# A change to a kernel

A Trainium2 kernel in raw Bass. Each change is traced through the code before it is run; then its result is given, and at the end why.

## The inputs

The reference program's inputs, by name, type and shape:

~~~text
x: float32 [32, 128, 128]
ctx_512: float32 [32, 128, 64]
g_xattn: float32 [1]
g_ffn: float32 [1]
L0_xattn_Wq: float32 [128, 1024]
L0_xattn_Wk: float32 [64, 1024]
L0_xattn_Wv: float32 [64, 1024]
L0_xattn_Wo: float32 [1024, 128]
L0_xattn_bo: float32 [128]
L0_ffn_gate_w: float32 [32, 128]
L0_ffn_gate_bias: float32 [32]
L0_ffn_expert_gate: float32 [32, 64, 128]
L0_ffn_expert_up: float32 [32, 64, 128]
L0_ffn_expert_down: float32 [32, 128, 64]
L0_ffn_shared_gate: float32 [128, 128]
L0_ffn_shared_up: float32 [128, 128]
L0_ffn_shared_down: float32 [128, 128]
~~~

## The kernel

This version passes the check below. Parts that the changes do not touch are left out, as marked.

~~~python
from contextlib import ExitStack
import concourse.bass as bass
from concourse import mybir
F32 = mybir.dt.float32
F32R = mybir.dt.float32r
BF16 = mybir.dt.bfloat16
I32 = mybir.dt.int32
ACT = mybir.ActivationFunctionType
ALU = mybir.AluOpType
AX_X = mybir.AxisListType.X
P = 128
NB = 32
D = 128
HEADS, HD, CD = 16, 64, 64
PAIRS = HEADS // 2
CB = 4
NCH = NB // CB
CT = CB * P
NE, EI = 32, 64
# ... lines 20 to 24 left out
WSTEP = WCOLS // NB
SCALE = float(HD) ** -0.5
# ... lines 27 to 38 left out
SLOTS = 6
# ... lines 40 to 50 left out
LATE = {NB - 2: 3, NB - 1: 12}
NORM_AT = {(8, 1): NB - 1}
def build(nc, x, ctx_nat, ctx_t, g_xattn, g_ffn, wq_t, wk_t, wv_t, wo, bo, router_t, router_bias, experts, out):
    with ExitStack() as stack:
        def sb(name, shape, dt=F32):
            return stack.enter_context(nc.sbuf_tensor(name, shape, dt))
        def sem(name):
            return stack.enter_context(nc.semaphore(name))
        def raw(ap):
            return ap.bitcast(F32)
        def flat(ap, n):
            return ap.rearrange({3: "p a b -> p (a b)", 4: "p a b c -> p (a b c)"}[n])
        x_sb = sb("x_sb", [P, NB, D])
# ... lines 64 to 71 left out
        wq_pair, wk_diag, wv_diag, wo_pair = (
# ... lines 73 to 79 left out
        a_hi = sb("a_hi", [P, PAIRS, P], F32R)
        a_lo = sb("a_lo", [P, PAIRS, P], F32R)
# ... lines 82 to 92 left out
        mean_var = sb("mean_var", [P, 2, NB, 2])
        mean_var_now = sb("mean_var_now", [P, CB, 2])
        ln_small = sb("ln_small", [P, 8, 2 * CB])
        rstd = sb("rstd", [P, 2, NB])
# ... lines 97 to 114 left out
        silu_low, risen = spare[:, 0:CB * NE], spare[:, CB * NE:2 * CB * NE]
        ln_large = spare[:, 0:8 * NB_SEAM].rearrange("p (k n) -> p k n", k=8)
        top_in_group = silu_low.rearrange("p (b g k) -> p b g k", b=CB, g=GROUPS)
        group_score = sb("group_score", [P, CB, GROUPS + 6])
        group_pick = sb("group_pick", [P, CB, 8])
        group_mask = sb("group_mask", [P, CB, GROUPS])
        masked = sb("masked", [P, CB, NE])
        expert_top = sb("expert_top", [P, CB, 8])
        expert_left = sb("expert_left", [P, CB, NE])
        weight = sb("weight", [P, CB, NE])
        weight_inv = sb("weight_inv", [P, CB])
        weight_rows = sb("weight_rows", [NE, CT])
        wbc = sb("wbc", [P, WBC_SLOTS, 2, CT])
        u_raw = (wbc[:, 0:2, :, :], wbc[:, 2:4, :, :], u_even, u_odd)
        rows_dram = nc.dram_tensor("rows_dram", (NCH, NE, CT), F32, kind="Internal").ap()
        inverse_dram = nc.dram_tensor("inverse_dram", (2, 2, 2 * CT), F32, kind="Internal").ap()
        bank = [stack.enter_context(nc.psum_tensor(f"bank{i}", [P, 512], F32)) for i in range(8)]
        scores_ps, ut_ps, small_ps = bank[0:2], bank[6], bank[7]
# ... lines 133 to 139 stand in the diff
        last_y_ps, last_out_ps = (y_ps[:, 0:CT // 2], route_ps[:, 0:CT // 2]), (misc_ps, gate_ps[1])
        x_in = [sem(f"x_in{n}") for n in range(NCH)]
        wqk_in = [sem("wqk_in0"), sem("wqk_in1")]
        wvo_in, small_in, router_in = sem("wvo_in"), sem("small_in"), sem("router_in")
        keys_in = [sem(f"keys_in{b}") for b in range(CB)]
        raw_in = [sem(f"raw_in{b}") for b in range(CB)]
        wraw_in = [sem("wraw_in0"), sem("wraw_in1")]
        maxrow_in = [sem("maxrow_in0"), sem("maxrow_in1")]
        result_free = sem("result_free")
        zeroed, const_step, const_ready = sem("zeroed"), sem("const_step"), sem("const_ready")
        neg_zeroed, neg_ready = sem("neg_zeroed"), sem("neg_ready")
        tanh_ready, bo_ready = sem("tanh_ready"), sem("bo_ready")
        fold_done, ahi_ready, alo_ready, c_ready = (
            sem("fold_done"), sem("ahi_ready"), sem("alo_ready"), sem("c_ready"))
        ln_step, xn_ready = [sem("ln_step"), sem("ln2_step")], sem("xn_ready")
        rstd_step, means_kept = [sem("rstd_step"), sem("rstd2_step")], sem("means_kept")
        newton_step = sem("newton_step")
        early_step, root_ready = sem("early_step"), sem("root_ready")
        xt_done, xhi_ready, xlo_ready = sem("xt_done"), sem("xhi_ready"), sem("xlo_ready")
        xt_begun, xhi_begun, xlo_begun = sem("xt_begun"), sem("xhi_begun"), sem("xlo_begun")
        g_done, ghi_ready, glo_ready = sem("g_done"), sem("ghi_ready"), sem("glo_ready")
# ... lines 161 to 189 left out
        def pairs_of(h):
            return slice(4 * h, 4 * h + 4)
        def rows(q):
            return slice(q * HD, q * HD + HD)
# ... lines 194 to 201 left out
        def halved(half):
            return slice(half * CT // 2, (half + 1) * CT // 2)
# ... lines 204 to 212 left out
        def rstd_level(seq, eng, which, n, batches, level):
# ... lines 214 to 219 left out
            if level == 0:
# ... lines 221 to 225 left out
                eng.tensor_scalar(w, variance, EPS, -0.5, ALU.add, ALU.mult).then_inc(stepped, 1)
# ... lines 227 to 230 left out
            elif level == 2:
                seq.wait_ge(stepped, base + 3)
                eng.tensor_scalar(first_guess, bits, GUESS_SCALE, None, ALU.mult).then_inc(stepped, 1)
            else:
                guesses = (first_guess, odd_guess, even_guess, rstd[:, which, batches])
                seq.wait_ge(stepped, base + level + 1)
                if newton_op == 0:
                    ins = eng.tensor_tensor(square, guesses[i], guesses[i], ALU.mult)
                elif newton_op == 1:
                    ins = eng.tensor_tensor(product, square, w, ALU.mult)
                elif eng is nc.vector:
                    ins = eng.scalar_tensor_tensor(guesses[i + 1], product, 1.5, guesses[i], ALU.add, ALU.mult)
                else:
                    eng.tensor_scalar(product, product, 1.5, None, ALU.add).then_inc(newton_step, 1)
                    seq.wait_ge(newton_step, i + 1)
                    ins = eng.tensor_tensor(guesses[i + 1], product, guesses[i], ALU.mult)
                ins.then_inc(stepped, 1)
# ... lines 248 to 251 left out
        def _(sp):
# ... lines 253 to 262 left out
            def load_max_row(t, parity, before):
                wait_first(maxt_ready, t + 1)
                wait_first(st_done, 4 * before + 4)
                for q in range(2):
                    sp.dma_start(raw(max_rows[q * HD:q * HD + 1, parity, :, :]),
                                 raw(max_t[q * PAIRS:(q + 1) * PAIRS, parity, :])).then_inc(maxrow_in[parity], 16)
# ... lines 269 to 284 left out
            def load_x(n):
                tiles = slice(CB * n, CB * n + CB)
                sp.dma_start(x_sb[:, tiles, :], x[:, tiles, :]).then_inc(x_in[n], 16)
            load_x(0)
            for h in range(2):
                sp.dma_start(wq_pair[:, pairs_of(h), :], wq_t[:, pairs_of(h), :]).then_inc(wqk_in[h], 16)
                if h == 0:
                    sp.wait_ge(zeroed, 1)
                for q in range(2):
                    load_diag(wk_diag, wk_t, q, pairs_of(h), wqk_in[h])
            load_raw(0, 0)
            sp.wait_ge(zeroed, 2)
            for q in range(2):
                load_diag(wv_diag, wv_t, q, slice(0, PAIRS), wvo_in)
            sp.dma_start(wo_pair, wo).then_inc(wvo_in, 16)
# ... lines 300 to 318 left out
            def attention(c, first, last):
                for b in range(CB):
                    t = CB * c + b
                    if not (first and b < 2) and not (last and b == CB - 1):
                        spread_inverse(t - 2, b % 2, 1)
                    if not (first and b == 0):
# ... lines 325 to 328 left out
                    if first and b == 0:
# ... lines 330 to 336 left out
                    if not (first and b == 0):
# ... lines 338 to 343 left out
                    if first:
# ... lines 345 to 362 left out
            def load_unit_1():
                wait_first(norm_ready, NB - 2)
# ... lines 365 to 376 left out
            def experts_of(c, first, last):
                for g in range(WBC_SLOTS, WBC_GROUPS):
                    if g == WBC_GROUPS - 1 and not first:
# ... lines 380 to 386 left out
            spread_sums(NB - 1, CB - 1)
# ... lines 388 to 391 left out
            store_inverse(NB - 1, (NB - 1) % 2)
            load_group(0, 2)
            for q in range(2):
                spread_inverse(NB - 1, (NB - 1) % 2, q)
# ... lines 396 to 398 left out
            for i in range(2):
                wait_first(result_ready, NCH + i)
                b = CB * (NCH - 1) + i * CB // 2
                sp.dma_start(out[:, b:b + CB // 2, :],
                             result[:, halved(i)].rearrange("p (b d) -> p b d", b=CB // 2)).then_inc(halves_out[i], 16)
# ... lines 404 to 407 left out
        def _(pool):
            nc.gpsimd.memset(wk_diag, 0.0).then_inc(zeroed, 1)
            nc.gpsimd.memset(wv_diag, 0.0).then_inc(zeroed, 1)
            nc.gpsimd.memset(ones_col[:], 1.0).then_inc(const_step, 1)
            nc.gpsimd.memset(ident[:], 0.0).then_inc(const_step, 1)
            nc.gpsimd.memset(raw(max_rows[:]), 0.0).then_inc(const_ready, 1)
# ... lines 414 to 419 left out
            def split_context(b, t, c):
# ... lines 421 to 423 left out
                nc.gpsimd.tensor_tensor(ctx_hi[:, b, :], ctx_raw[:, b, :], ones_col[:].broadcast_to([P, P]), ALU.mult)\
                    .then_inc(ctxhi_ready, 1)
                pool.wait_ge(ctxhi_ready, t + 1)
                nc.gpsimd.tensor_tensor(ctx_lo[:, b, :], ctx_raw[:, b, :], raw(ctx_hi[:, b, :]), ALU.subtract)\
                    .then_inc(ctx_ready, 1)
            def split_weights(slot, t, nth, contexts):
# ... lines 430 to 432 left out
                nc.gpsimd.tensor_tensor(w_hi[:, cols], w_raw[:, slot, :], ones_col[:].broadcast_to([P, WSTEP]),
                                        ALU.mult).then_inc(wsplit_hi, 1)
                pool.wait_ge(wsplit_hi, t + 1)
                nc.gpsimd.tensor_tensor(w_lo[:, cols], w_raw[:, slot, :], raw(w_hi[:, cols]), ALU.subtract)\
                    .then_inc(wsplit_ready, 1)
            def add_bias(t, c):
                pool.wait_ge(xn_ready, CB * (c + 1))
                tile = x_sb[:, bass.ds(t, 1), :].rearrange("p a d -> p (a d)")
                nc.gpsimd.tensor_tensor(tile, tile, bo_gated[:], ALU.add).then_inc(bias_added, 1)
            for b in range(CB):
                split_context(b, b, 0)
            pool.wait_ge(ctx_ready, CB)
            pool.wait_ge(const_ready, 5)
            def x2t_low(c, parity):
                pool.wait_ge(x2hi_ready, c + 1)
                nc.gpsimd.tensor_tensor(x2t_lo[:, parity, :], x2t[:], raw(x2t_hi[:, parity, :]), ALU.subtract)\
                    .then_inc(x2lo_ready, 1)
            def inverse_root(which, n, batches):
                for level in range(GUESS_LEVELS, RSTD_LEVELS):
                    rstd_level(pool, nc.gpsimd, which, n, batches, level)
            def attention(c, first, last):
                for b in range(CB):
                    t = CB * c + b
                    split_weights(b % 2, t, 2 * c + b // 2, NB if last else t + CB)
# ... lines 457 to 466 stand in the diff
                for u in range(UNITS - 2 if last else UNITS):
                    n = UNITS * c + u
                    pool.wait_ge(hidhi_ready, n + 1)
                    wait(pool, down_done, free_of(SLOTS, c, u))
                    nc.gpsimd.tensor_tensor(hid_lo[:, u % SLOTS, :], hid[:, u % HIDS, :], raw(hid_hi[:, u % SLOTS, :]),
                                            ALU.subtract).then_inc(hidlo_ready, 1)
                    if u == 4 and not last:
                        x2t_low(c + 1, 1 - parity)
            in_all_chunks(experts_low)
        @block.scalar
        def _(act):
            def xt_high(i):
                act.wait_ge(xt_done, i + 1)
                wait(act, g_done, 8 * i)
                nc.scalar.activation(xnt_hi[:], ut_ps[:], ACT.Copy).then_inc(xhi_ready, 1)
            def xt_high_half(half):
                act.wait_ge((xt_begun, xt_done)[half], 1)
                nc.scalar.activation(xnt_hi[:, halved(half)], xt_ps[half][:, halved(half)], ACT.Copy)\
                    .then_inc((xhi_begun, xhi_ready)[half], 1)
            def g_high(g, ring, banks=range(4), ps=g_ps):
                for j in banks:
                    act.wait_ge(g_done, 4 * g + j + 1)
                    wait(act, st_done, 8 * g - 8)
                    nc.scalar.activation(g_hi[:, ring, 2 * j:2 * j + 2, :],
                                         ps[j][:].rearrange("p (h n) -> p h n", h=2), ACT.Copy)\
                        .then_inc(ghi_ready, 1)
            def max_out(t, parity, loads_before):
                act.wait_ge(maxt_done, t + 1)
                wait(act, maxrow_in[parity], 32 * loads_before)
                nc.scalar.activation(max_t[:, parity, :], small_ps[0:HEADS, 0:P], ACT.Copy).then_inc(maxt_ready, 1)
            def u_out(t, slot, h):
                act.wait_ge(u_done, 4 * t + 2 + h)
                if h == 0 and (not isinstance(t, int) or t >= CB):
                    act.wait_ge(norm_ready, t - CB + 1)
                nc.scalar.activation(u_raw[slot][:, 0, h, :], u_ps[h][:], ACT.Copy).then_inc(u_ready, 2 - h)
            def sums_out(t, slot):
                act.wait_ge(u_done, 4 * t + 4)
                nc.scalar.activation(u_raw[slot][:, 1, 0, :], sums_ps[:], ACT.Copy).then_inc(u_ready, 1)
            def x2t_out(c, ps=misc_ps):
                act.wait_ge(xt_done, NCH + c + 1)
                wait(act, x2lo_ready, c)
                nc.scalar.activation(x2t[:], ps[:], ACT.Copy).then_inc(x2t_ready, 1)
            def x2t_high(c, parity):
                act.wait_ge(x2t_ready, c + 1)
                wait(act, up_done, UNITS * (c - 1))
                nc.scalar.activation(x2t_hi[:, parity, :], x2t[:], ACT.Copy).then_inc(x2hi_ready, 1)
            def sigmoid_high(c, ps=route_ps):
                act.wait_ge(logits_done, c + 1)
                nc.scalar.activation(ps[:, 3 * CB * NE:4 * CB * NE], ps[:, 0:CB * NE], ACT.Tanh, scale=0.5).then_inc(sig_ready, 1)
            def sigmoid_low(c, ps=route_ps):
# ... lines 517 to 533 stand in the diff
            act.wait_ge(small_in, 16 * 3)
# ... lines 535 to 543 stand in the diff
                                     early_ps[0][0][i][:].rearrange("p (h n) -> p h n", h=4),
                                     ACT.Copy, scale=tanh_g[:, 0:1]).then_inc(c_ready, 1)
            def exp_of(t, h, q):
                k = 2 * h + q
                act.wait_ge(st_done, 4 * t + k + 1)
                wait(act, u_done, 4 * t)
                nc.scalar.activation(probs_t[:, k, :, :], st_ps[h][q][:].rearrange("p (h n) -> p h n", h=4), ACT.Exp)\
                    .then_inc(exp_ready, 1)
            def attention(c, first, last):
                for b in range(CB):
                    t = CB * c + b
                    exp_of(t, 0, 0)
                    exp_of(t, 0, 1)
                    if first and b == 0:
                        max_out(1, 1, 0)
                    exp_of(t, 1, 0)
                    exp_of(t, 1, 1)
                    if b == 1 and not last:
                        xt_high(c + 1)
# ... lines 563 to 572 left out
                    if b % 2 == 1 and not last:
                        g_high(2 * c + 2 + b // 2, b // 2)
# ... lines 575 to 580 left out
            def weights_out(c, ps=misc_ps):
                act.wait_ge(wt_done, c + 1)
                wait(act, rows_out, 16 * c)
                nc.scalar.activation(weight_rows[:], ps[0:NE, :], ACT.Copy).then_inc(wt_ready, 1)
            in_chunks(act, attention)
            weights_out(0, y_ps)
            def hidden_high(c, u):
                act.wait_ge(hid_ready, UNITS * c + u + 1)
                wait(act, down_done, free_of(SLOTS, c, u))
                nc.scalar.activation(hid_hi[:, u % SLOTS, :], hid[:, u % HIDS, :], ACT.Copy).then_inc(hidhi_ready, 1)
            def y_out(c):
                act.wait_ge(down_done, UNITS * (c + 1))
                nc.scalar.activation(y_t, y_ps[:], ACT.Copy).then_inc(yt_ready, 1)
            def last_y_out(half):
                if half == 0:
# ... lines 596 to 598 left out
                nc.scalar.activation(y_t[:, halved(half)], last_y_ps[half], ACT.Copy).then_inc(yt_ready, 1)
            def experts_of(c, parity, first, last):
                for u in range(UNITS):
# ... lines 602 to 609 left out
                    elif not first:
                        hidden_high(c - 1, UNITS - 2 + u)
                    if u == LAG - 1 and not first:
                        y_out(c - 1)
                    if routed_at(c, u, 0) and not first:
# ... lines 615 to 629 left out
        def _(dve):
# ... lines 631 to 656 left out
            def apply(which, t, batches=range(CB)):
                for b in batches:
                    nc.vector.tensor_scalar(xn[:, b, :], tile_of(t + b),
                                            mean_var[:, which, bass.ds(t + b, 1), 0], rstd[:, which, bass.ds(t + b, 1)],
                                            ALU.subtract, ALU.mult).then_inc(xn_ready, 1)
# ... lines 662 to 669 left out
            def xt_low(i):
                dve.wait_ge(xhi_ready, i + 1)
                nc.vector.tensor_tensor(xnt_lo[:], ut_ps[:], raw(xnt_hi[:]), ALU.subtract).then_inc(xlo_ready, 1)
            def xt_low_half(half):
                dve.wait_ge((xhi_begun, xhi_ready)[half], 1)
                nc.vector.tensor_tensor(xnt_lo[:, halved(half)], xt_ps[half][:, halved(half)], raw(xnt_hi[:, halved(half)]),
                                        ALU.subtract).then_inc((xlo_begun, xlo_ready)[half], 1)
            def g_low(g, ring, banks=range(4), ps=g_ps):
                for j in banks:
                    dve.wait_ge(ghi_ready, 4 * g + j + 1)
                    nc.vector.tensor_tensor(g_lo[:, ring, 2 * j:2 * j + 2, :],
                                            ps[j][:].rearrange("p (h n) -> p h n", h=2),
                                            raw(g_hi[:, ring, 2 * j:2 * j + 2, :]), ALU.subtract)\
                        .then_inc(glo_ready, 1)
            def take_max(t, parity, h, q, ps=scores_ps):
                dve.wait_ge(smax_done, 4 * t + 2 * h + q + 1)
                wait(dve, maxt_done, t - 1)
                first = q * PAIRS + 4 * h
                nc.vector.tensor_reduce(row_max[:, parity, first:first + 4],
# ... lines 689 to 694 left out
            def normalise(t, slot):
# ... lines 696 to 698 left out
                nc.vector.tensor_tensor(u_t[:, slot % 2, :, :].rearrange("p i n -> p (i n)"),
                                        u_raw[slot][:, 0, :, :].rearrange("p h n -> p (h n)"),
                                        inverse_bc.rearrange("p h n -> p (h n)"), ALU.mult).then_inc(norm_ready, 1)
# ... lines 702 to 706 left out
            def step(ins):
                ins.then_inc(route_step, 1)
# ... lines 709 to 727 left out
            def sigmoid_high(c):
# ... lines 729 to 733 left out
                step(nc.vector.tensor_scalar(risen, quarter(3), 0.5, 0.5, ALU.mult, ALU.add))
            def sigmoid_low(c):
                so_far(c)
                step(nc.vector.tensor_tensor(quarter(1), silu_low, quarter(1), ALU.mult))
            def sigmoid_rise(c):
                so_far(c)
                step(nc.vector.tensor_tensor(risen, risen, quarter(1), ALU.subtract))
            def sigmoid_risen(c):
                so_far(c)
                step(nc.vector.scalar_tensor_tensor(risen, quarter(0), -1.0, risen, ALU.is_gt, ALU.mult))
# ... lines 744 to 773 left out
            def mask_experts(c):
                so_far(c)
                step(nc.vector.tensor_tensor(
                    flat(masked[:], 3).rearrange("p (b e) -> p b e", e=GE),
                    quarter(3).rearrange("p (b e) -> p b e", e=GE),
                    flat(group_mask[:], 3).unsqueeze(2).broadcast_to([P, CB * GROUPS, GE]), ALU.mult))
# ... lines 780 to 787 left out
            def picked_scores(c):
                so_far(c)
                step(nc.vector.scalar_tensor_tensor(quarter(0), flat(expert_left[:], 3), PICKED,
                                                    quarter(2), ALU.is_equal, ALU.mult))
# ... lines 792 to 800 left out
            def weights_of(c):
# ... lines 802 to 804 left out
                nc.vector.scalar_tensor_tensor(weight[:], by_tile(quarter(0)), ROUTED_SCALING,
                                               weight_inv[:].unsqueeze(2).broadcast_to([P, CB, NE]),
                                               ALU.mult, ALU.mult).then_inc(weight_ready, 1)
# ... lines 808 to 812 left out
                for level in route_levels[a:b]:
                    level(0)
            nc.vector.memset(c_pair[:, 0:4, :], 0.0).then_inc(warm_ready, 1)
            nc.vector.memset(raw(neg_ones[:]), 0.0).then_inc(neg_zeroed, 1)
            dve.wait_ge(neg_zeroed, 1)
            for q in range(2):
                nc.vector.memset(raw(neg_ones[q * HD:q * HD + 1, :]), -1.0).then_inc(neg_ready, 1)
            chunk_stats(0)
            variance = mean_var[:, 0, 0:CB, 1]
            nc.vector.tensor_scalar(early_v, variance, EPS, None, ALU.add).then_inc(early_step, 1)
            nc.vector.tensor_scalar(early_w, variance, EPS, -0.5, ALU.add, ALU.mult).then_inc(early_step, 1)
            dve.wait_ge(root_ready, 1)
            nc.vector.reciprocal(early_guess, early_root).then_inc(early_step, 1)
            dve.wait_ge(early_step, 3)
            nc.vector.tensor_tensor(early_square, early_guess, early_guess, ALU.mult).then_inc(early_step, 1)
            dve.wait_ge(early_step, 4)
            nc.vector.tensor_tensor(early_product, early_square, early_w, ALU.mult).then_inc(early_step, 1)
            dve.wait_ge(early_step, 5)
            nc.vector.scalar_tensor_tensor(rstd[:, 0, 0:CB], early_product, 1.5, early_guess, ALU.add, ALU.mult)\
# ... lines 832 to 849 stand in the diff
            g_low(1, 1, range(4), bank)
            chunk_stats_begin(1)
            for h in range(2):
                for q in range(2):
                    take_max(1, 1, h, q, early_ps[1][h])
            dve.wait_ge(router_in, 32)
            dve.wait_ge(const_ready, 5)
            chunk_stats_end(1)
            def take_maxima(t, parity, h):
                for q in range(2):
                    take_max(t, parity, h, q)
            def first_attention():
                for b in range(CB):
                    take_maxima(b + 2, b % 2, 0)
                    if b == 0:
                        for level in range(GUESS_LEVELS):
                            rstd_level(dve, nc.vector, 0, 1, slice(CB, 2 * CB), level)
                    else:
                        chunk_stats(STATS_AT[b][0])
                    take_maxima(b + 2, b % 2, 1)
                    if b == 0:
                        for level in range(GUESS_LEVELS, RSTD_LEVELS):
                            rstd_level(dve, nc.vector, 0, 1, slice(CB, 2 * CB), level)
# ... lines 873 to 876 left out
                    if b == CB - 1:
                        residual(0)
                        chunk_stats(STATS_AT[b][1])
                        for level in range(GUESS_LEVELS):
                            rstd_level(dve, nc.vector, 0, 2, slice(2 * CB, NB), level)
# ... lines 882 to 885 left out
                    if b % 2 == 1:
                        g_low(2 + b // 2, b // 2)
                    if b == 1:
                        chunk_stats(STATS_AT[1][2])
            def last_attention():
                for b in range(CB):
                    t = NB - CB + b
# ... lines 893 to 895 left out
                    if b == 0:
                        for level in range(GUESS_LEVELS):
                            rstd_level(dve, nc.vector, 1, 0, slice(0, NB_SEAM), level)
                    if b < 2:
                        take_maxima(t + 2, b, 1)
                    if b == 0:
                        for level in range(GUESS_LEVELS, RSTD_LEVELS):
                            rstd_level(dve, nc.vector, 1, 0, slice(0, NB_SEAM), level)
# ... lines 904 to 933 left out
            def steady_attention(c):
                for b in range(CB):
# ... lines 936 to 949 left out
                    if b % 2 == 1:
                        g_low(2 * c + 2 + b // 2, b // 2)
# ... lines 952 to 955 left out
            residual(NB - 3)
            normalise(NB - 2, CB - 2)
            invert(NB - 1, (NB - 1) % 2)
            def levels_at(c, parity, u, place, first, last):
                if first:
# ... lines 961 to 963 left out
                if first and place == 1:
# ... lines 965 to 967 left out
                if c == 1 and place == 1:
                    if u == 1:
                        for b in range(CB):
                            batch_stats(NB - CB + b, b)
                    if u == 2:
                        for b in range(CB):
                            batch_mean(NB - CB + b, b)
                        keep_means(NB - CB)
                    if 3 <= u < 3 + RSTD_LEVELS:
                        rstd_level(dve, nc.vector, 1, 1, slice(NB_SEAM, NB), u - 3)
# ... lines 978 to 983 left out
            def result_of(c, half=None):
                cols, batches = slice(0, CT), slice(CB * c, CB * c + CB)
                if half is not None:
                    cols, batches = halved(half), slice(CB * c + half * CB // 2, CB * c + (half + 1) * CB // 2)
                dve.wait_ge(y_done, c + 1 + (half or 0))
                dve.wait_ge(result_free, 16 * c + 16)
                nc.vector.scalar_tensor_tensor(
                    result[:, cols], (misc_ps if half is None else last_out_ps[half])[:, cols], tanh_g[:, 1:2],
                    x_sb[:, batches, :].rearrange("p b d -> p (b d)"), ALU.mult, ALU.add)\
                    .then_inc(result_ready, 1)
            def gate_up(c, u):
# ... lines 995 to 997 left out
                if u == 0:
                    wait(dve, hidlo_ready, free_of(HIDS, c, u))
                    nc.vector.tensor_tensor(hid[:, u % HIDS, :], silu_g[:, u % 2, :], up_ps[u % UPS][:], ALU.mult)\
                        .then_inc(hid_ready, 1)
                else:
                    nc.vector.tensor_tensor(up_ps[u % UPS][:], silu_g[:, u % 2, :], up_ps[u % UPS][:], ALU.mult)\
                        .then_inc(gated_ready, 1)
            def weigh_hidden(c, u):
# ... lines 1006 to 1012 left out
                nc.vector.tensor_tensor(hid[:, u % HIDS, :], up_ps[u % UPS][:], wbc[:, group % WBC_SLOTS, i, :],
                                        ALU.mult).then_inc(hid_ready, 1)
            def experts_of(c, parity, first, last):
                for u in range(UNITS):
                    if u == 0:
                        if not first:
                            weigh_hidden(c - 1, UNITS - 1)
                    gate_up(c, u)
                    levels_at(c, parity, u, 0, first, last)
                    if u > 1:
                        weigh_hidden(c, u - 1)
                    levels_at(c, parity, u, 1, first, last)
                    if u == X2_AT and c + 2 < NCH:
                        ln2_apply(c + 2, CB * (c + 2))
                    if u == 6 and not first:
# ... lines 1028 to 1030 left out
            for u in (UNITS - 2, UNITS - 1):
                dve.wait_ge(hidhi_ready, UNITS * (NCH - 1) + u + 1)
                nc.vector.tensor_tensor(hid_lo[:, u % SLOTS, :], hid[:, u % HIDS, :], raw(hid_hi[:, u % SLOTS, :]),
                                        ALU.subtract).then_inc(last_lo_ready, 1)
# ... lines 1035 to 1037 left out
        def _(pe):
            def split_product(ps, w, x, start=True, stop=True):
                (wh, wl), (xh, xl) = w, x
                nc.tensor.matmul(ps, wh, xh, start=start, stop=False)
                nc.tensor.matmul(ps, wl, xh, start=False, stop=False)
                return nc.tensor.matmul(ps, wh, xl, start=False, stop=stop)
            def transpose_norm(n, ps):
                pe.wait_ge(xn_ready, CB * n + CB)
                for i in range(CB):
                    ins = nc.tensor.transpose(ps[:, i * P:(i + 1) * P], xn[:, i, :], ident[:])
                ins.then_inc(xt_done, 1)
            def transpose_half(half):
                pe.wait_ge(xn_ready, 2 * half + 2)
                for i in range(2 * half, 2 * half + 2):
                    ins = nc.tensor.transpose(xt_ps[half][:, i * P:(i + 1) * P], xn[:, i, :], ident[:])
                ins.then_inc((xt_begun, xt_done)[half], 1)
            def g_project(ring, chunk, bank_free, banks=range(4), ps=bank):
                if bank_free is None:
                    pe.wait_ge(xlo_begun, 1)
                else:
                    pe.wait_ge(xlo_ready, chunk + 1)
                for j in banks:
# ... lines 1060 to 1067 stand in the diff
                        ins = split_product(ps[j][:, i * 2 * P:(i + 1) * 2 * P],
                                            (a_hi[:, p, :], a_lo[:, p, :]), (xnt_hi[:, cols], xnt_lo[:, cols]))
                    ins.then_inc(g_done, 1)
            def max_scores(t, b, nth, h, ps=scores_ps):
                pe.wait_ge(ghi_ready, 4 * nth + 2 * h + 2)
                if ps is scores_ps:
                    if b % 2 == 0 and h == 0:
                        pe.wait_ge(glo_ready, 4 * nth + 2)
                    wait(pe, max_ready, 4 * t - 2 if h == 0 and isinstance(t, int) and t == 2 else 4 * t + 2 * h)
                pe.wait_ge(ctx_ready, t + 1)
                cols = slice((b % 2) * P, (b % 2 + 1) * P)
                for i in range(4):
                    for q in range(2):
                        ins = nc.tensor.matmul(ps[q][:, i * P:(i + 1) * P],
                                               g_hi[rows(q), (b // 2) % 2, 4 * h + i, cols], ctx_hi[rows(q), b % CB, :],
                                               start=True, stop=True)
                        if i == 3:
                            ins.then_inc(smax_done, 1)
            def transpose_max(t, parity):
# ... lines 1087 to 1090 left out
            def scores(t, b, nth, h, loads, projections):
                if h == 0:
                    pe.wait_ge(maxrow_in[b % 2], 32 * loads)
                    pe.wait_ge(glo_ready, 4 * (nth if projections is None else projections - 1) + 4)
                wait(pe, u_ready, 4 * t + 2 * h - 2)
                cols = slice((b % 2) * P, (b % 2 + 1) * P)
# ... lines 1097 to 1108 left out
            def weigh(t, b, h, loads):
# ... lines 1110 to 1112 left out
                for q in range(2):
                    ins = nc.tensor.matmul(u_ps[h][rows(q), :], ctx_keys[:, b, :],
                                           probs_t[:, 2 * h + q, :, :].rearrange("p i n -> p (i n)"),
                                           start=True, stop=True)
                ins.then_inc(u_done, 2 - h)
            def sum_up():
                for q in range(2):
                    for h in range(2):
                        strip = slice((2 * q + h) * P // 4, (2 * q + h + 1) * P // 4)
                        ins = nc.tensor.matmul(sums_ps[strip, :], ones_sum[:],
                                               probs_t[:, 2 * h + q, :, :].rearrange("p i n -> p (i n)"),
                                               start=True, stop=True)
                ins.then_inc(u_done, 1)
            def route(c, ps):
                pe.wait_ge(x2t_ready, c + 1)
                for i in range(CB):
                    ins = nc.tensor.matmul(ps[:, i * NE:(i + 1) * NE], x2t[:, i * P:(i + 1) * P], router_w[:],
                                           start=True, stop=True)
                ins.then_inc(logits_done, 1)
            def transpose_weights(c, ps):
                pe.wait_ge(weight_ready, c + 1)
                for i in range(CB):
                    ins = nc.tensor.transpose(ps[0:NE, i * P:(i + 1) * P], weight[:, i, :], ident[:])
                ins.then_inc(wt_done, 1)
            def project_out(t, parity, maxima, ps=small_ps[:, D:2 * D]):
                pe.wait_ge(norm_ready, t + 1)
                pe.wait_ge(maxt_ready, maxima)
# ... lines 1140 to 1149 stand in the diff
                    nc.tensor.matmul(ps[:], weights[:, 0, :], weights[:, 0:4, :], start=True, stop=True)
# ... lines 1151 to 1173 stand in the diff
            def attention(c, first, last):
                for b in range(CB):
                    t = CB * c + b
                    nth = 2 * c + b // 2
                    projections = {0: 2 * c + 2, 2: None if last else 2 * c + 3}.get(b)
                    if first and b == 0:
                        scores(0, 0, 0, 0, 1, projections)
                        max_scores(2, 2, 1, 0)
                        pe.wait_ge(c_ready, 2)
                        transpose_max(1, 1)
                        scores(0, 0, 0, 1, 1, None)
                        max_scores(2, 2, 1, 1)
                    else:
                        if not (last and b >= 2):
                            max_scores(t + 2, b + 2, nth + 1, 0)
                        scores(t, b, nth, 0, nth + 1, projections)
                        scores(t, b, nth, 1, nth + 1, None)
                        if not (last and b >= 2):
                            max_scores(t + 2, b + 2, nth + 1, 1)
                    if b == 1:
                        transpose_norm(c + 1, ut_ps)
                    if last and b == CB - 1:
                        pe.wait_ge(max_ready, 4 * NB)
                        transpose_norm(c + 2, scores_ps[1])
                        pe.wait_ge(x2_ready, t - 3)
                    if not (first and b < 3):
                        project_out(t - 3, (b + 1) % 2, t + 1 if last and b == CB - 1 else t + 2)
                    weigh(t, b, 0, c + 1)
                    if not (last and b >= 2):
                        transpose_max(t + 2, b % 2)
                    if last and b == 1:
                        route(0, ut_ps)
                    if b % 2 == 1 and not last:
                        g_project(b // 2, c + 1, ((max_ready, 4 * (t + 2) + 3), (exp_ready, 4 * t + 1)), range(4), g_ps)
                    weigh(t, b, 1, c + 1)
                    sum_up()
            pe.wait_ge(neg_ready, 2)
            in_chunks(pe, attention)
# ... lines 1212 to 1218 stand in the diff
            x2_halves = [(x2t_hi[:, i, :], x2t_lo[:, i, :]) for i in range(2)]
            def down(c, u):
                n = UNITS * c + u
                if n >= UNITS * NCH - 2:
                    pe.wait_ge(last_lo_ready, n - (UNITS * NCH - 3))
                else:
                    pe.wait_ge(hidlo_ready, n + 1)
                if u == 0:
                    wait(pe, yt_ready, c)
                halves_of = [(slice(0, CT), y_ps[:])]
                if c == NCH - 1:
                    halves_of = [(halved(i), last_y_ps[i]) for i in range(2)]
                for i, (cols, ps) in enumerate(halves_of):
                    ins = split_product(ps, weight_halves(2, u), (hid_hi[:, u % SLOTS, cols], hid_lo[:, u % SLOTS, cols]),
                                        start=u == 0, stop=u == UNITS - 1)
                    if n == UNITS * NCH - 1 and i == 0:
                        ins.then_inc(last_half_done, 1)
                ins.then_inc(down_done, 1)
            def transpose_y(c, half=None):
                pe.wait_ge(yt_ready, c + 1 + (half or 0))
                ps = misc_ps if half is None else last_out_ps[half]
                for i in range(CB) if half is None else range(half * CB // 2, (half + 1) * CB // 2):
                    ins = nc.tensor.transpose(ps[:, i * P:(i + 1) * P], y_t[:, i * P:(i + 1) * P], ident[:])
                ins.then_inc(y_done, 1)
            def experts_of(c, parity, first, last):
                for u in range(UNITS):
                    if u == 0:
# ... lines 1246 to 1251 stand in the diff
                    split_product(up_ps[u % UPS][:], weight_halves(1, u), x2_halves[parity]).then_inc(up_done, 1)
                    if first and u == LAG:
                        pe.wait_ge(wt_ready, 1)
                    if u >= LAG:
                        if not (last and u >= UNITS + LAG - LAST_LAG):
                            down(c, u - LAG)
                    elif not first:
                        down(c - 1, UNITS - LAG + u)
                    if u == 0 and first:
                        pe.wait_ge(x2t_ready, 2)
                    for t, at in LATE.items():
                        if first and u == at - 1:
                            pe.wait_ge(x2_ready, t)
                            project_out(t, t % 2, NB, misc_ps[:, 0:D])
                    if u == UNITS - 1 and c + 2 < NCH:
                        pe.wait_ge(wt_ready, c + 2)
                        transpose_norm(NCH + c + 2, misc_ps)
                    if routed_at(c, u, 1):
                        pe.wait_ge(weight_ready, c + 1)
                        if first:
                            pe.wait_ge(u_ready, 4 * NB)
                        route(c + 1, route_ps)
                    if u == 5 and not first:
# ... lines 1275 to 1279 left out
                    if u == WEIGHTS_AT and not last:
                        if first:
                            pe.wait_ge(x2_ready, NB)
# ... lines 1283 to 1285 left out
            pe.wait_ge(wsplit_ready, NB)
# ... lines 1287 to 1291 left out
def kernel(x, ctx_512, g_xattn, g_ffn, L0_xattn_Wq, L0_xattn_Wk, L0_xattn_Wv, L0_xattn_Wo, L0_xattn_bo,
# ... lines 1293 to 1308 left out
    arrays = {
        "x": lay(np.asarray(x).transpose(1, 0, 2)), "ctx_nat": lay(ctx.transpose(1, 0, 2)), "ctx_t": lay(np.tile(ctx.reshape(NB * P, CD).T, (2, 1))),
# ... lines 1311 to 1316 left out
    ins = [nc.dram_tensor(n, a.shape, F32, kind="ExternalInput").ap() for n, a in arrays.items()]
    out = nc.dram_tensor("out", (P, NB, D), F32, kind="ExternalOutput").ap()
    build(nc, *ins, out)
    r = run_bass_kernel_spmd(nc, [arrays], core_ids=[0])
    return lay(np.asarray(r.results[0]["out"]).transpose(1, 0, 2))
~~~

## The check

Each version is built for the chip and then run in the instruction-level simulator with its race detector on. The run must end, and the outputs must be finite and agree with the reference within bounds. A version can fail by a data race, a semaphore race, a deadlock, NaN or inf, wrong values, a read of memory that it has not written, or a refusal by the build. The simulator fills memory that was never written with NaN and refuses most reads of bytes that still belong to an earlier tile.

## Change 1, to the kernel above

~~~diff
--- before.py
+++ after.py
@@ -133,7 +133,7 @@
         st_ps = (bank[2:4], bank[4:6])
         u_ps, sums_ps = bank[3:5], bank[5]
         g_ps = (bank[0], bank[1], bank[6], bank[2])
-        fold_ps = (bank[0], bank[2])
+        fold_ps = bank[0:4]
         xt_ps = bank[6:8]
         early_ps = ((bank[6:8], bank[4:6]), (bank[0:2], bank[4:6]))
         gate_ps, up_ps, route_ps, y_ps, misc_ps = bank[0:2], bank[2:5], bank[5], bank[6], bank[7]
@@ -457,10 +457,10 @@
                     add_bias(t, c)
                     if last and b == 2:
                         x2t_low(0, 0)
+                    if first and b == CB - 1:
+                        inverse_root(0, 2, slice(2 * CB, NB))
                     if not last:
                         split_context(b, t + CB, c + 1)
-                if first:
-                    inverse_root(0, 2, slice(2 * CB, NB))
             pool.wait_ge(bo_ready, 1)
             in_chunks(pool, attention)
             def experts_low(c, parity, first, last):
@@ -517,17 +517,18 @@
                 act.wait_ge(route_step, steps_before(c) + 1)
                 nc.scalar.activation(silu_low, ps[:, CB * NE:2 * CB * NE], ACT.Silu if c > 0 else ACT.Exp)\
                     .then_inc(sig_ready, 1)
-            def a_high(i):
-                act.wait_ge(fold_done, i + 1)
-                half = slice(4 * i, 4 * i + 4)
-                nc.scalar.activation(a_hi[:, half, :], fold_ps[i][:].rearrange("p (h n) -> p h n", h=4), ACT.Copy,
+            def a_high(j):
+                act.wait_ge(fold_done, j // 2 + 1)
+                nc.scalar.activation(a_hi[:, 2 * j:2 * j + 2, :],
+                                     fold_ps[j][:, 0:2 * P].rearrange("p (h n) -> p h n", h=2), ACT.Copy,
                                      scale=SCALE).then_inc(ahi_ready, 1)
             act.wait_ge(early_step, 1)
             nc.scalar.activation(early_root, early_v, ACT.Sqrt).then_inc(root_ready, 1)
             nc.scalar.activation(tanh_g[:], early_v[:, 0:2], ACT.Tanh)
             a_high(0)
             xt_high_half(0)
-            a_high(1)
+            for j in range(1, 4):
+                a_high(j)
             g_high(0, 0, range(2), bank)
             xt_high_half(1)
             g_high(0, 0, range(2, 4), bank)
@@ -535,9 +536,9 @@
             nc.scalar.activation(tanh_g[:], gates[:], ACT.Tanh).then_inc(tanh_ready, 1)
             act.wait_ge(tanh_ready, 1)
             nc.scalar.activation(bo_gated[:], bo_bc[:], ACT.Copy, scale=tanh_g[:, 0:1]).then_inc(bo_ready, 1)
-            g_high(1, 1, range(3), bank)
+            g_high(1, 1, range(2), bank)
             max_out(0, 0, 0)
-            g_high(1, 1, range(3, 4), bank)
+            g_high(1, 1, range(2, 4), bank)
             for i in range(2):
                 act.wait_ge(fold_done, i + 3)
                 nc.scalar.activation(c_pair[:, 4 * i:4 * i + 4, :],
@@ -832,18 +833,20 @@
                 .then_inc(rstd_step[0], RSTD_STEPS)
             dve.wait_ge(rstd_step[0], RSTD_STEPS)
             apply(0, 0, range(2))
-            def a_low(i):
-                dve.wait_ge(ahi_ready, i + 1)
-                half = slice(4 * i, 4 * i + 4)
-                nc.vector.scalar_tensor_tensor(a_lo[:, half, :], fold_ps[i][:].rearrange("p (h n) -> p h n", h=4), SCALE,
-                                               raw(a_hi[:, half, :]), ALU.mult, ALU.subtract).then_inc(alo_ready, 1)
+            def a_low(j):
+                dve.wait_ge(ahi_ready, j + 1)
+                nc.vector.scalar_tensor_tensor(a_lo[:, 2 * j:2 * j + 2, :],
+                                               fold_ps[j][:, 0:2 * P].rearrange("p (h n) -> p h n", h=2), SCALE,
+                                               raw(a_hi[:, 2 * j:2 * j + 2, :]), ALU.mult, ALU.subtract)\
+                    .then_inc(alo_ready, 1)
             a_low(0)
             xt_low_half(0)
+            for j in range(1, 4):
+                a_low(j)
             apply(0, 0, range(2, 4))
-            a_low(1)
-            g_low(0, 0, range(2), bank)
+            g_low(0, 0, range(1), bank)
             xt_low_half(1)
-            g_low(0, 0, range(2, 4), bank)
+            g_low(0, 0, range(1, 4), bank)
             for h in range(2):
                 for q in range(2):
                     take_max(0, 0, h, q, early_ps[0][h])
@@ -1060,8 +1063,7 @@
                     if bank_free is not None:
                         s, value = bank_free[j // 2]
                         wait(pe, s, value + j % 2)
-                    if j % 2 == 0:
-                        pe.wait_ge(alo_ready, j // 2 + 1)
+                    pe.wait_ge(alo_ready, j + 1)
                     for i in range(2):
                         p = 2 * j + i
                         cols = slice(ring * 2 * P, (ring + 1) * 2 * P)
@@ -1140,10 +1142,12 @@
                 for p in range(PAIRS):
                     ins = nc.tensor.matmul(ps, u_t[:, parity, p, :], c_pair[:, p, :], start=p == 0, stop=p == PAIRS - 1)
                 ins.then_inc(attn_done, 1)
-            def fold(left, right, i, ps):
+            def fold(left, right, i, banks):
                 for j in range(4):
                     p = 4 * i + j
-                    ins = nc.tensor.matmul(ps[:, j * P:(j + 1) * P], left[:, p, :], right[:, p, :], start=True, stop=True)
+                    each = 4 // len(banks)
+                    ins = nc.tensor.matmul(banks[j // each][:, j % each * P:(j % each + 1) * P], left[:, p, :],
+                                           right[:, p, :], start=True, stop=True)
                 ins.then_inc(fold_done, 1)
             def keep_busy(products, weights, ps):
                 for _ in range(products):
@@ -1151,23 +1155,24 @@
             pe.wait_ge(warm_ready, 1)
             keep_busy(WARM_UP, c_pair, small_ps)
             pe.wait_ge(wqk_in[0], 16 * 3)
-            fold(wq_pair, wk_diag, 0, fold_ps[0])
+            fold(wq_pair, wk_diag, 0, fold_ps[0:2])
             pe.wait_ge(const_ready, 5)
             transpose_half(0)
             pe.wait_ge(wqk_in[1], 16 * 3)
-            fold(wq_pair, wk_diag, 1, fold_ps[1])
-            g_project(0, 0, None, range(2))
+            fold(wq_pair, wk_diag, 1, fold_ps[2:4])
+            g_project(0, 0, None, range(3))
             transpose_half(1)
-            g_project(0, 0, None, range(2, 4))
+            g_project(0, 0, None, range(3, 4))
             pe.wait_ge(xlo_ready, 1)
             max_scores(0, 0, 0, 0, early_ps[0][0])
             max_scores(0, 0, 0, 1, early_ps[0][1])
-            g_project(1, 0, ((glo_ready, 1), (glo_ready, 3)))
+            g_project(1, 0, ((glo_ready, 1), (glo_ready, 3)), range(3))
             transpose_max(0, 0)
+            g_project(1, 0, ((glo_ready, 1), (glo_ready, 3)), range(3, 4))
             pe.wait_ge(wvo_in, 16 * 3)
-            fold(wv_diag, wo_pair, 0, early_ps[0][0][0])
+            fold(wv_diag, wo_pair, 0, early_ps[0][0][0:1])
             pe.wait_ge(maxt_ready, 1)
-            fold(wv_diag, wo_pair, 1, early_ps[0][0][1])
+            fold(wv_diag, wo_pair, 1, early_ps[0][0][1:2])
             pe.wait_ge(glo_ready, 4 + 2)
             max_scores(1, 1, 0, 0, early_ps[1][0])
             max_scores(1, 1, 0, 1, early_ps[1][1])
@@ -1212,7 +1217,6 @@
             pe.wait_ge(u_ready, 4 * NB - 2)
             pe.wait_ge(x2_ready, NB - 3)
             project_out(NB - 3, (NB - 3) % 2, NB)
-            transpose_weights(0, y_ps)
             def weight_halves(kind, u):
                 cols = slice(kind * FW + u * P, kind * FW + (u + 1) * P)
                 return w_hi[:, cols], w_lo[:, cols]
@@ -1246,6 +1250,8 @@
                         pe.wait_ge(x2lo_ready, c + 1)
                     wait(pe, silu_ready, free_of(2, c, u))
                     split_product(gate_ps[u % 2][:], weight_halves(0, u), x2_halves[parity]).then_inc(gate_done, 1)
+                    if first and u == 0:
+                        transpose_weights(0, y_ps)
                     if first and u == 2:
                         pe.wait_ge(u_ready, 4 * NB)
                     wait(pe, hid_ready, free_of(UPS, c, u))
~~~

### Trace

1. Hunks in order:
 - `fold_ps`: (bank 0, bank 2) becomes banks 0 to 3.
 - Pool: `inverse_root(0, 2, ...)` moves from after the first chunk's loop to b = 3, before `split_context(3, 7, 1)`.
 - ACT: `a_high` now runs four times over two pairs each (`ahi_ready` 1..4).
 - ACT: `max_out(0, 0, 0)` sits after two `g_high` banks of group 1, not three.
 - DVE: `a_low` runs four times (`alo_ready` 1..4), and `apply` and `g_low` are reordered.
 - PE: `g_project` waits `alo_ready` j+1 for every j.
 - PE: `fold` takes a list of banks.
 - PE: the prologue is reordered (3+1 banks in both projections, with `transpose_max` between).
 - PE: `transpose_weights(0, y_ps)` moves behind gate product 0.

2. Fold indexing. With two banks, `each` = 2. Fold 0 gives j=0,1 to bank 0 columns 0:256 and j=2,3 to bank 1; the expression `j % each * P` parses as (j % each)·P. Fold 1 puts pairs 4,5 in bank 2 and 6,7 in bank 3. `a_high(j)` reads `fold_ps[j][:, 0:2 * P]` into `a_hi[:, 2j:2j+2]`, so j=3 takes bank 3 and pairs 6,7. The shape is [P,2,P] on both sides. The value folds pass `early_ps[0][0][0:1]`, a list of one bank, so `each` = 4 and bank 6 gets columns 0:512; `[1:2]` gives bank 7. The later reader of `early_ps[0][0][i]` with h=4 matches.

3. Fold waits. `a_high(j)` waits `fold_done` j//2+1: 1,1,2,2. The increment hangs on the fourth matmul of each fold, and the Trainium skill's TensorE page says matmuls complete in program order, so both banks of the fold have landed. The `fold_done` total stays 4 and `i + 3` for c_pair still means folds 3 and 4.

4. Does the projection overwrite a fold bank still being read? `g_project(0, 0, None, range(3))` writes bank j after `alo_ready` j+1. `a_low(j)` is the last reader of bank j, and it waited `ahi_ready` j+1, so `a_high(j)` is finished too. The operands are pairs 2j and 2j+1, exactly what `a_low(j)` finished. For j=3: bank 3, `alo_ready` 4. Closed by `pe.wait_ge(alo_ready, j + 1)`. Bank 1 and bank 3 have no other printed use this early; warm-up writes bank 7.

5. Could the new prologue order make a cycle?
 PE: fold 0, half 0, fold 1, g0, g1, g2, half 1, g3.
 ACT: a0, xt half 0, a1, a2, a3, g0, g1, xt half 1, g2, g3.
 DVE: a0, xt half 0, a1..a3, apply 2..3, g0, xt half 1, g1..g3.
 DVE a1..a3 need only ACT a1..a3, which need folds 0 and 1. PE's fold 1 waits a DMA and comes after half 0, which needs `xn_ready` 2, already applied. PE g2 needs `alo_ready` 3. Half 1 needs `xn_ready` 4 from the apply, which comes after a3 and waits on nothing later. ACT xt half 1 needs `xt_done` 1, after PE g2. DVE g0 needs `ghi_ready` 1. Nothing waits backwards.

6. Half 1 writes xnt columns 256:512 while g3 of ring 0 reads `ring * 2 * P` = 0:256 only. The readers are disjoint. Half 0 is guarded by `xlo_begun`.

7. `max_scores(0, ...)` writes banks 6,7. `pe.wait_ge(xlo_ready, 1)` follows xt half 1 on DVE, whose half 0 read of bank 6 is earlier in the strict FIFO and has also signalled `xlo_begun`. `ghi_ready` 2 and 4 are both reached by ACT without PE help beyond g3. Then ring 1: j=0,1,2 wait `glo_ready` 1,2,3, each meaning bank j of ring 0 has been read; j=3 waits 4, now behind `transpose_max(0, 0)`.

8. `transpose_max` in the middle. Its waits are left out; its input is row_max, made by DVE's four `take_max(0, ...)`, which follow `g_low(0)` and precede `g_low(1)`. Those need `smax_done` 1..4, issued by PE already. So it needs nothing from ring 1. ACT: g_high(1) banks 0,1 wait `g_done` 5,6, done before it. `max_out` waits `maxt_done` 1. Then banks 2,3 wait 7,8; g3 on PE depends on DVE only (`glo_ready` 4, `alo_ready` 4). No cycle. Fold into bank 7 still waits `maxt_ready` 1. `max_scores(1, ...)` into banks 0,1 still waits `glo_ready` 6, after both have been read; banks 4,5 are emptied by take_max(0).

9. First steady use of bank 3: scores tile 0 go to st banks 2,3 and wait `glo_ready` 4·(2−1)+4 = 8. All ring-1 reads are complete.

10. Pool move: `split_context(3, 7, 1)` now waits behind DVE's guess levels in b=3. Does DVE need context 7 to get there? `take_maxima(5, ...)` needs `ctx_ready` 6, supplied at Pool b=1. `residual(0)` takes PE's `project_out(0)`, needing `norm_ready` 1 and `maxt_ready` 5, from tile 4, context 4 from Pool b=0. `add_bias(3)` precedes the root. Context 7 is first used by `max_scores(7)`, at t=5. `chunk_stats` at b=3 needs x loads; where SP issues those is left out, so whether one sits behind a wait on `ctx_ready` 8 cannot be settled. The printed consumers show no such need. The data of the root (rstd guesses, `newton_step`) is touched in the same internal order, with its own waits retained per level.

11. Moved `transpose_weights(0, y_ps)`. Gate product 0 now writes bank 0 before `weight_ready` 1. Is bank 0 still being read? Its last users are max scores; the last attention's b=3 has `pe.wait_ge(max_ready, 4 * NB)`. The last g reads of bank 0 precede those. Router chunk 0 works in `ut_ps`, bank 6 (`route(0, ut_ps)`), and chunk 1's x2 transpose is in bank 1, protected before gate 1 by `pe.wait_ge(x2t_ready, 2)` at the end of u=0. Operands: `x2lo_ready` 1 and `wsplit_ready` NB are waited for. So bank 0 is free.

12. Bank 6 and the weights: `transpose_weights` keeps its `weight_ready` wait, which follows the router's reads. ACT's `weights_out(0, y_ps)` waits `wt_done` 1 before its expert loop. PE reaches it after gate 0, which needs x2t_low(0, 0) on Pool at the last chunk's b=2, fed by ACT's high part. That ACT copy's call is in left-out lines; `experts_low` on Pool calls only chunk c+1, and ACT's chunk-0 copy must precede the Pool's in-attention wait, therefore not behind `weights_out`. Gate 0's SiLU on ACT comes after `weights_out`, and PE does not wait for it before the transpose. The first `down` into bank 6 waits `wt_ready` 1 at u = LAG. Up product 0 still follows the transpose.

13. Legality: the new fold reads are one PSUM tensor input plus SBUF on DVE, within the PSUM page's limit of one; outputs are SBUF. Nothing new on GpSimd touches PSUM.

14. Weighing: no fault appears in the printed lines. The riskiest new access is gate product 0 into bank 0 before the router has finished, closed by `pe.wait_ge(max_ready, 4 * NB)`; next is the projection into banks 0 to 3, closed by `pe.wait_ge(alo_ready, j + 1)`. The remaining uncertainty is SP's left-out queue order around the Pool move. The forecast is a pass.

Verdict before the run: it passes the check (chance of passing: 87 in 100).

### Result

The version passed the check. It also gave the right result on a Trainium2 chip.

## Why change 1 passed

A near version failed with a data race:

~~~text
PsumBankConflict: PSUM bank conflict (core 0): DVE READ(bank0) and the earlier Activation READ(bank0) both use PSUM bank 0, partitions 0-31, and nothing orders them: the earlier instruction is Activation instruction #5 and engine DVE is only synchronized with Activation instructions through #3.
Prior Instruction I-1564 : ACT Activation wait:S[fold_done]>=1 out=[dt.float32r@a_hi_set+256:[[1024, 128], [1, 256]]] in=[dt.float32@bank0_set+256:[[512, 128], [1, 256]], 0, 0.125, 0] func=ActivationFunctionType.Copy  update:S[ahi_ready]++1
[cut]
~~~

From that version to this one (the hunks that bear on the fault; one other is left out):

~~~diff
--- before.py
+++ after.py
@@ -134,5 +134,5 @@
         u_ps, sums_ps = bank[3:5], bank[5]
         g_ps = (bank[0], bank[1], bank[6], bank[2])
-        fold_ps = (bank[0], bank[2])
+        fold_ps = bank[0:4]
         xt_ps = bank[6:8]
         early_ps = ((bank[6:8], bank[4:6]), (bank[0:2], bank[4:6]))
@@ -521,5 +521,5 @@
                 act.wait_ge(fold_done, j // 2 + 1)
                 nc.scalar.activation(a_hi[:, 2 * j:2 * j + 2, :],
-                                     fold_ps[j // 2][:, halved(j % 2)].rearrange("p (h n) -> p h n", h=2), ACT.Copy,
+                                     fold_ps[j][:, 0:2 * P].rearrange("p (h n) -> p h n", h=2), ACT.Copy,
                                      scale=SCALE).then_inc(ahi_ready, 1)
             act.wait_ge(early_step, 1)
@@ -837,5 +837,5 @@
                 dve.wait_ge(ahi_ready, j + 1)
                 nc.vector.scalar_tensor_tensor(a_lo[:, 2 * j:2 * j + 2, :],
-                                               fold_ps[j // 2][:, halved(j % 2)].rearrange("p (h n) -> p h n", h=2), SCALE,
+                                               fold_ps[j][:, 0:2 * P].rearrange("p (h n) -> p h n", h=2), SCALE,
                                                raw(a_hi[:, 2 * j:2 * j + 2, :]), ALU.mult, ALU.subtract)\
                     .then_inc(alo_ready, 1)
@@ -1143,8 +1143,10 @@
                     ins = nc.tensor.matmul(ps, u_t[:, parity, p, :], c_pair[:, p, :], start=p == 0, stop=p == PAIRS - 1)
                 ins.then_inc(attn_done, 1)
-            def fold(left, right, i, ps):
+            def fold(left, right, i, banks):
                 for j in range(4):
                     p = 4 * i + j
-                    ins = nc.tensor.matmul(ps[:, j * P:(j + 1) * P], left[:, p, :], right[:, p, :], start=True, stop=True)
+                    each = 4 // len(banks)
+                    ins = nc.tensor.matmul(banks[j // each][:, j % each * P:(j % each + 1) * P], left[:, p, :],
+                                           right[:, p, :], start=True, stop=True)
                 ins.then_inc(fold_done, 1)
             def keep_busy(products, weights, ps):
@@ -1154,9 +1156,9 @@
             keep_busy(WARM_UP, c_pair, small_ps)
             pe.wait_ge(wqk_in[0], 16 * 3)
-            fold(wq_pair, wk_diag, 0, fold_ps[0])
+            fold(wq_pair, wk_diag, 0, fold_ps[0:2])
             pe.wait_ge(const_ready, 5)
             transpose_half(0)
             pe.wait_ge(wqk_in[1], 16 * 3)
-            fold(wq_pair, wk_diag, 1, fold_ps[1])
+            fold(wq_pair, wk_diag, 1, fold_ps[2:4])
             g_project(0, 0, None, range(3))
             transpose_half(1)
~~~

The place most easily broken is the pair of PSUM readers of each fold product. ACT's `a_high` runs ahead of DVE's `a_low`: `a_low(j)` waits only `dve.wait_ge(ahi_ready, j + 1)`, so ACT may already be in `a_high(j + 1)`.

`fold_ps = bank[0:4]`, read through `fold_ps[j][:, 0:2 * P]`, gives each j its own bank. `a_low(0)` reads bank 0 while `a_high(1)` reads bank 1. PE's `fold` fills that layout, and `pe.wait_ge(alo_ready, j + 1)` holds each projection until both reads of bank j are over.

The near version read `fold_ps[j // 2][:, halved(j % 2)]`, which puts j = 0 and j = 1 in one bank. I-1564 writes `a_hi_set+256` from `bank0_set+256`: that is `a_high(1)`. Counting the printed ACT calls (Sqrt, Tanh, `a_high(0)`, `xt_high_half(0)`, `a_high(1)`) makes it #5, and `ahi_ready` 1 covers #3. The cut DVE reader is therefore likely `a_low(0)`.

The deciding rule is in the message and on the Trainium skill's PSUM page: two engines must not access one bank and quadrant together, two reads at disjoint columns included. The old kernel was protected because each `a_high(i)` took a whole bank.

The trace in hindsight. The forecast was right. Steps 2 and 4 hold the facts that decide it: j has bank j, and `a_low(j)` follows `a_high(j)`. The trace used them only against a PE overwrite; it never asked whether ACT's next read shares a bank with DVE's read, the fault of the near version.

Step 14 ranks the risks badly, though its wait is the right one: gate product 0 does come before chunk 0's routing has finished, but that router writes `ut_ps`, bank 6, and `pe.wait_ge(max_ready, 4 * NB)` covers bank 0 by guarding the maximum reads of banks 0 and 1. The access to weigh first was ACT's next fold read beside DVE's. Step 7 is incomplete: the h = 0 call of `max_scores(0, ...)` writes banks 6 and 7, but the h = 1 call writes banks 4 and 5, which have no earlier printed use.

Step 12's "must precede" is a guess, since the ACT call is left out. Step 10's doubt about SP's order and step 8's unseen waits of `transpose_max` also rested on left-out lines. The pass settles all three as to deadlock.

To carry over. When a PSUM evacuation shared by ACT and DVE is cut into finer pieces with one semaphore step each, check that every later piece ACT reads with nothing ordering it after DVE's read lies in another bank or quadrant than the one DVE is reading; disjoint columns of a bank do not help.
